# A change to a kernel

A Trainium2 kernel in raw Bass. Each change is traced through the code before it is run; then its result is given, and at the end why.

## The kernel

This version passes the check below. Parts that the changes do not touch are left out, as marked.

~~~python
from contextlib import ExitStack
import numpy as np
import concourse.bass as bass
from concourse import mybir
F32 = mybir.dt.float32
BF16 = mybir.dt.bfloat16
ALU = mybir.AluOpType
ACT = mybir.ActivationFunctionType
AX_X = mybir.AxisListType.X
P = 128
HEADS = 8
HD = P // HEADS
# ... lines 13 to 15 left out
T = 1024
NT = T // P
HALF = 512
TPH = HALF // P
# ... lines 20 to 23 left out
LOW = -1
TERMS = [128, 512, 256, 0, 1, 2, 4, 8, 16, 32, 64, LOW]
NM = len(TERMS)
M_LOW = TERMS.index(LOW)
M_128 = TERMS.index(128)
M_TILES = TERMS.index(512)
M_SHIFT = TERMS.index(1)
SHIFTS = TERMS[M_SHIFT:M_LOW]
NV = M_LOW
SLOTS, QUADS = 3, 4
POOL_PRODUCTS = ((1, 0), (1, 1), (2, 0))
TERM_BUFS = 4
# ... lines 36 to 39 left out
PSA_V_TOK, PSA_FK_TOK, PSA_SCORES, PSA_SCORES_T, PSA_X, PSA_K, PSA_Q, PSA_V = range(8)
PSA_AHEAD = 2 * 4
N_PRODUCTS = (4, 6, 8)
N_SOFTMAX_STEPS = 5
N_CONV_STEPS = 2 * TAPS - 1
N_FRONT = 3
N_HIDDEN = 4
X3, C4, LOGITS = range(N_FRONT)
N_GATE_STEPS = 24
def upto(b, per_batch, n):
# ... lines 50 to 57 stand in the diff
    def __init__(self, sem, per_batch):
        self.sem, self.per_batch = sem, per_batch
    def start(self, eng, b):
        self.eng, self.b, self.n = eng, b, 0
    def __call__(self, ins):
        self.n += 1
        ins.then_inc(self.sem, 1)
        self.eng.wait_ge(self.sem, upto(self.b, self.per_batch, self.n))
    def done(self):
        assert self.n == self.per_batch, (self.n, self.per_batch)
def block_kernel(nc, x, Wqkv, Wo, conv_w, gate_W, W1, b1, W2, b2, Ws1, bs1, Ws2, bs2, route_scale, out):
    B = x.shape[0]
    x_tok = x.rearrange("b (j p) c -> b p j c", p=P)
    out_tok = out.rearrange("b (j p) c -> b p j c", p=P)
    with ExitStack() as ctx:
# ... lines 73 to 81 left out
        head_sel = sb("head_sel", [P, HEADS])
        head_mask = sb("head_mask", [P, P])
        slot_sel = sb("slot_sel", [P, SLOTS, 32])
        ksum_sel = sb("ksum_sel", [P, 32])
        mask = sb("mask", [P, NT, NM, HEADS])
# ... lines 87 to 115 left out
        logit = sb("logit", [P, NT, NM, HEADS])
        top = sb("top", [P, NT, HEADS])
        prob = sb("prob", [P, NT, NM, HEADS])
        den = sb("den", [P, NT, HEADS])
        rden = sb("rden", [P, NT, HEADS])
        zden = sb("zden", [P, NT, HEADS])
        wgt = sb("wgt", [P, NT, NM, HEADS])
# ... lines 123 to 128 left out
        qexp, fqT = sb("qexp", [P, T]), sb("fqT", [P, T])
        ksum = sb("ksum", [P, 1])
        kv = sb("kv", [P, P])
        prods = sb("prods", [P, 2 * QUADS, T])
# ... lines 133 to 137 left out
        low_terms = space[:, n_terms:n_terms + T].rearrange("p (j c) -> p j c", c=P)
# ... lines 139 to 151 left out
        psG = psum("psG", [P, 2, HALF])
        psH = psum("psH", [P, HALF])
        psY = psum("psY", [P, HALF])
        psF = psum("psF", [P, 2, HALF])
# ... lines 156 to 168 left out
        kv_summed, kv_ready = sem("kv_summed"), sem("kv_ready")
        prod_ready, group_summed = sem("prod_ready"), sem("group_summed")
        logit_ready, prob_ready, softmax_step = sem("logit_ready"), sem("prob_ready"), sem("softmax_step")
        v_shifted, low_ready, low_used = sem("v_shifted"), sem("low_ready"), sem("low_used")
        pool_prod_ready = sem("pool_prod_ready")
        terms_ready, terms_summed = sem("terms_ready"), sem("terms_summed")
        conv_step, hT_ready, y_ready, yc_ready = sem("conv_step"), sem("hT_ready"), sem("y_ready"), sem("yc_ready")
        ss2_ready, x2_ready, ss3_ready, xn3_ready = sem("ss2_ready"), sem("x2_ready"), sem("ss3_ready"), sem("xn3_ready")
        front_full, front_free = sem("front_full"), sem("front_free")
        hidden_full, hidden_free = sem("hidden_full"), sem("hidden_free")
        gates_turned = sem("gates_turned")
        gate_spread, gated = sem("gate_spread"), sem("gated")
        gate_step, gT_ready, experts_summed = sem("gate_step"), sem("gT_ready"), sem("experts_summed")
        ss4_ready, out_ready = sem("ss4_ready"), sem("out_ready")
        softmax_chain = Chain(softmax_step, N_SOFTMAX_STEPS)
        conv_chain = Chain(conv_step, N_CONV_STEPS)
        def bank(tile):
            return tile // TPH, bass.ts(tile % TPH, P)
        def product(eng, s, q):
            off = TERMS[SLOTS * q + s]
            t0 = HALF if off == 512 else 0
            return eng.tensor_tensor(prods[:, QUADS * (s % 2) + q, t0:T], qT[:, t0:T],
                                     kT[:, PRE - off + t0:PRE - off + T], ALU.mult)
        def x2_of(u):
# ... lines 193 to 205 stand in the diff
        def _(sp):
            sp.dma_start(x_in[:], x_tok[0]).then_inc(x_in_ld, 16)
            sp.dma_start(wqkv[:], Wqkv).then_inc(wqkv_ld, 16)
            sp.dma_start(cw[:], conv_w).then_inc(conv_ld, 16)
            sp.dma_start(wo[:], Wo).then_inc(wo_ld, 16)
            sp.dma_start(x_res[:], x_tok[0]).then_inc(x_res_ld, 16)
            sp.wait_ge(w_zeroed, 2)
            sp.dma_start(w1[:, 0:EXPERTS * HID].rearrange("d (e h) -> d e h", e=EXPERTS),
                         W1.rearrange("e d h -> d e h")).then_inc(ffn_ld, 16)
# ... lines 215 to 223 left out
            sp.dma_start(rscale[:], route_scale.rearrange("(a n) -> a n", a=1).to_broadcast([P, 1])).then_inc(ffn_ld, 16)
# ... lines 225 to 230 left out
            def shift_v(b):
                sp.wait_ge(psA_free, freed(b, PSA_V_TOK, 1))
                for n, off in enumerate(SHIFTS):
                    sp.dma_start(v_shift[off:P, n], v_tok[0:P - off]).then_inc(v_shifted, 16)
                    sp.dma_start(v_shift[0:off, n, 1:NT], v_tok[P - off:P, 0:NT - 1]).then_inc(v_shifted, 16)
            def store(u):
                sp.wait_ge(out_ready, upto(u, TPH, TPH))
                tiles = slice(u % 2 * TPH, (u % 2 + 1) * TPH)
                sp.dma_start(out_tok[u // 2][:, tiles], y_out[:, tiles]).then_inc(out_stored[u % 2], 16)
            for b in range(B + 1):
                if b < B - 1:
                    load_next(b)
                if b < B:
# ... lines 244 to 246 left out
                if 1 <= b < B:
# ... lines 248 to 250 left out
            store(2 * B - 1)
            for half in range(2):
                sp.wait_ge(out_stored[half], upto(B, N_DMA, 0))
        N_FFN_LD = 16 * 12
        @block.gpsimd
        def _(pool):
# ... lines 257 to 266 left out
            def constants():
                nc.gpsimd.affine_select(out=head_sel[:], in_=head_sel[:], compare_op=ALU.is_ge, fill=0.0, base=0,
                                        pattern=[[-HD, HEADS]], channel_multiplier=1)
                v = head_mask[:].rearrange("p (h d) -> p h d", h=HEADS)
                nc.gpsimd.affine_select(out=v, in_=v, compare_op=ALU.is_ge, fill=0.0, base=0,
                                        pattern=[[-HD, HEADS], [0, HD]], channel_multiplier=1).then_inc(pool_set, 1)
                pool.wait_ge(pool_set, 2)
                nc.gpsimd.affine_select(out=head_sel[:], in_=head_sel[:], compare_op=ALU.is_ge, fill=0.0, base=HD - 1,
                                        pattern=[[HD, HEADS]], channel_multiplier=-1)
                nc.gpsimd.affine_select(out=v, in_=v, compare_op=ALU.is_ge, fill=0.0, base=HD - 1,
                                        pattern=[[HD, HEADS], [0, HD]], channel_multiplier=-1).then_inc(pool_set, 1)
                pool.wait_ge(pool_set, 3)
                for s in range(SLOTS):
                    nc.gpsimd.tensor_copy(slot_sel[:, s, HEADS * s:HEADS * s + HEADS], head_sel[:])
                nc.gpsimd.memset(kT[:, 0:PRE], 0.0)
                nc.gpsimd.memset(vT[:, 0:VPRE], 0.0).then_inc(consts_ready, 1)
            def more_constants():
                for m, off in enumerate(TERMS):
                    v = mask[:, :, m, :]
                    if off == LOW:
                        nc.gpsimd.memset(v, -BIG)
                    else:
                        nc.gpsimd.affine_select(out=v, in_=v, compare_op=ALU.is_ge, fill=-BIG, base=-off,
                                                pattern=[[P, NT], [0, HEADS]], channel_multiplier=1)
                for n, off in enumerate(SHIFTS):
# ... lines 292 to 301 left out
            def rstd_of(var, src, scale, rstd, step, value, cols):
                nc.gpsimd.tensor_scalar(var[:, cols], src, scale, EPS, ALU.mult, ALU.add).then_inc(step, 1)
                pool.wait_ge(step, value)
                return nc.gpsimd.tensor_tensor(rstd[:, cols], var[:, cols], neg_half[:, cols], ALU.pow)
            def ln1(b):
# ... lines 307 to 309 left out
                nc.gpsimd.tensor_scalar(neg_mean[:, b % 3, :], mv[:, :, 0], -1.0, 0.0, ALU.mult, ALU.add)
                rstd_of(var1, mv[:, :, 1], 1.0, rstd1, ln1_step, upto(b, 2, 1), slice(0, NT)).then_inc(ln1_step, 1)
                pool.wait_ge(ln1_step, upto(b, 2, 2))
                nc.gpsimd.tensor_tensor(nmr1[:], neg_mean[:, b % 3, :], rstd1[:], ALU.mult).then_inc(ln1_ready, 1)
            def products(b, slots):
                for s in slots:
                    if s == 1:
                        pool.wait_ge(psA_free, freed(b - 1, PSA_Q, 1))
                        pool.wait_ge(y_ready, upto(b, 2, 0))
                    else:
                        pool.wait_ge(group_summed, upto(b, 2, 1))
                    for q in range(QUADS):
                        if (s, q) in POOL_PRODUCTS:
                            product(nc.gpsimd, s, q).then_inc(pool_prod_ready, 1)
            def conv_start(b):
# ... lines 325 to 327 left out
                else:
                    pool.wait_ge(hT_ready, upto(b, 2, 0))
                conv_chain.start(pool, b)
                conv_chain(nc.gpsimd.tensor_scalar(convT[:], vT[:, VPRE:VPRE + T], cw[:, TAPS - 1:TAPS], 0.0,
                                                   ALU.mult, ALU.add))
            def conv_taps(b, shifts):
                for shift in shifts:
                    conv_chain(nc.gpsimd.tensor_scalar(tapT[:], vT[:, VPRE - shift:VPRE - shift + T],
                                                       cw[:, TAPS - 1 - shift:TAPS - shift], 0.0,
                                                       ALU.mult, ALU.add))
                    conv_chain(nc.gpsimd.tensor_tensor(convT[:], convT[:], tapT[:], ALU.add))
            def ln2(u):
                pool.wait_ge(ss2_ready, u + 1)
                cols = slice(u % 2 * TPH, (u % 2 + 1) * TPH)
                rstd_of(var2, ss2[:, cols], 1.0 / P, rstd2, ln2_step, u + 1, cols).then_inc(ln2_ready, 1)
            def ln3(u):
                pool.wait_ge(ss3_ready, u + 1)
                cols = slice(u % 2 * TPH, (u % 2 + 1) * TPH)
                rstd_of(var3, ss3[:, cols], 1.0 / P, rstd3, ln3_step, upto(u, 2, 1), cols).then_inc(ln3_step, 1)
                pool.wait_ge(ln3_step, upto(u, 2, 2))
                nc.gpsimd.tensor_tensor(nmr3[:, cols], neg_mean[:, u // 2 % 3, cols], rstd3[:, cols],
                                        ALU.mult).then_inc(ln3_ready, 1)
            def ln4(u):
                pool.wait_ge(ss4_ready, u + 1)
                cols = slice(u % 2 * TPH, (u % 2 + 1) * TPH)
                rstd_of(var4, ss4[:, cols], 1.0 / P, rstd4, ln4_step, u + 1, cols).then_inc(ln4_ready, 1)
            ln1(0)
            constants()
            more_constants()
            products(0, (1,))
            for b in range(B + 1):
                attn, ffn, more = b < B, b >= 1, b < B - 1
# ... lines 360 to 369 stand in the diff
                    conv_start(b)
                    conv_taps(b, range(1, TAPS))
                    conv_chain.done()
                if ffn and attn:
                    ln4(u0)
                if attn:
                    ln2(2 * b)
                if more:
# ... lines 378 to 385 stand in the diff
                    ln4(u0)
                    ln4(u1)
        @block.scalar
        def _(act):
            def copy(dst, src):
                return nc.scalar.activation(dst, src, ACT.Copy)
            def evacuate(b, use, half, dst):
                act.wait_ge(psA_full, filled(b, use, half))
                copy(dst, psA[:, half, :]).then_inc(psA_free, 1)
# ... lines 395 to 401 left out
            def keep_normed(b):
                act.wait_ge(yc_ready, upto(b, 2, 0))
                copy(xn_res[:], xn[:]).then_inc(xn_kept, 1)
            def evacuate_x(b):
                for half in range(2):
                    evacuate(b - 1, PSA_X, half, xnT[:, bass.ts(half, HALF)])
# ... lines 408 to 410 left out
            def evacuate_q(b):
                for half in range(2):
                    evacuate(b - 1, PSA_Q, half, qT[:, bass.ts(half, HALF)])
# ... lines 414 to 417 left out
            def features(b):
# ... lines 419 to 422 left out
                act.wait_ge(low_used, b)
                nc.scalar.activation(fqT[:], qT[:], ACT.Relu).then_inc(q_feat, 1)
# ... lines 425 to 431 left out
            def scores(b):
                for half in range(2):
                    evacuate(b, PSA_SCORES, half, scoresT[:, bass.ts(half, HALF)])
            def exponentials(b):
                act.wait_ge(logit_ready, upto(b, 1, 1))
                nc.scalar.activation(prob[:], logit[:], ACT.Exp, scale=float(HD) ** -0.5).then_inc(prob_ready, 1)
            def unit_tiles(u):
                return range(u % 2 * TPH, (u % 2 + 1) * TPH)
            def half_cols(u):
                return bass.ts(u % 2, HALF)
            def norm2(u):
                act.wait_ge(yc_ready, u + 1)
# ... lines 444 to 446 left out
            def norm3_squares(u):
                for n, j in enumerate(unit_tiles(u)):
# ... lines 449 to 458 left out
            def evacuate_x3(u):
                act.wait_ge(front_full, upto(u, N_FRONT, 1))
                copy(x3T[:, half_cols(u)], front(u, X3)).then_inc(front_free, 1)
            def gate_logits(u):
                act.wait_ge(front_full, upto(u, N_FRONT, 2))
                copy(gate_shared[:, half_cols(u)], front(u, C4)).then_inc(front_free, 1)
                act.wait_ge(front_full, upto(u, N_FRONT, 3))
# ... lines 466 to 469 left out
            def hidden(u, chunks):
                if u == 0:
                    act.wait_ge(ffn_ld, N_FFN_LD)
                for c in chunks:
                    act.wait_ge(hidden_full, upto(u, N_HIDDEN, c + 1))
                    nc.scalar.activation(hid[:, c, half_cols(u)], hidden_bank(u, c), ACT.Gelu,
                                         bias=b1c[:, c:c + 1]).then_inc(hidden_free, 1)
# ... lines 477 to 479 left out
            def gates_expert_major(u):
                act.wait_ge(gates_turned, u + 1)
                parts = psG[0:24, 1, :].bitcast(BF16)[:, 0:HALF]
                copy(gT[:], parts).then_inc(gT_ready, 1)
                copy(hid[0:24, 4, half_cols(u)], parts).then_inc(gT_ready, 1)
            def norm4(u):
                act.wait_ge(experts_summed, u + 1)
                y = outputs(u)
                for n, j in enumerate(unit_tiles(u)):
                    last = nc.scalar.activation(squares4[:, j, :], y[:, bass.ts(n, P)], ACT.Square, accum_out=ss4[:, j:j + 1])
# ... lines 490 to 496 left out
            for b in range(B + 1):
                attn, ffn, more = b < B, b >= 1, b < B - 1
                u0, u1 = 2 * b - 2, 2 * b - 1
                if attn:
# ... lines 501 to 504 left out
                    if ffn:
                        evacuate_x3(u0)
                    if ffn:
                        gate_logits(u0)
                    keep_normed(b)
                    if ffn:
# ... lines 511 to 513 left out
                    if ffn:
# ... lines 515 to 517 left out
                        gates_expert_major(u0)
# ... lines 519 to 522 left out
                    if ffn:
                        gate_logits(u1)
                    if more and b:
                        normalise1(b + 1)
                    if ffn:
                        hidden(u1, range(0, 2))
                        norm4(u0)
                    if more:
                        evacuate_x(b + 1)
                    if ffn:
                        hidden(u1, range(2, 4))
                        shared_hidden(u1)
                    if more:
# ... lines 536 to 539 left out
                    if ffn:
                        gates_expert_major(u1)
                    norm2(2 * b)
                    if not more:
# ... lines 544 to 546 left out
                    if more:
                        evacuate_v(b + 1)
                    if more and b:
                        features(b + 1)
                    if more:
# ... lines 552 to 556 left out
                        if ffn:
                            norm4(u1)
                else:
# ... lines 560 to 569 left out
                    gates_expert_major(u0)
                    hidden(u1, range(4))
                    shared_hidden(u1)
                    gates_expert_major(u1)
# ... lines 574 to 576 left out
        def _(dve):
# ... lines 578 to 591 left out
            def centre_weights():
# ... lines 593 to 599 left out
                nc.vector.tensor_scalar(row_mean[:], row_mean[:], 1.0 / P, None, ALU.mult).then_inc(w_means, 1)
                dve.wait_ge(w_means, 2)
                nc.vector.tensor_scalar(wo[:], wo[:], row_mean[:, 0:1], None, ALU.subtract)
                nc.vector.tensor_tensor(w2[:], w2[:], row_mean[:, 1:1 + CH].unsqueeze(2).to_broadcast([P, CH, P]),
                                        ALU.subtract).then_inc(w_centred, 1)
            def key_features(b):
                dve.wait_ge(k_feat, upto(b, 1, 1))
                nc.vector.scalar_tensor_tensor(out=fkT[:], in0=kexp[:], scalar=1.0, in1=fkT[:], op0=ALU.min,
                                               op1=ALU.add, accum_out=ksum[:]).then_inc(fk_ready, 1)
            def query_features(b):
# ... lines 610 to 628 stand in the diff
                pz = psA[:].rearrange("p a (j r) -> p (a j) r", r=P)
                z0 = 32 * (M_LOW // SLOTS) + HEADS * (M_LOW % SLOTS)
                nc.vector.tensor_scalar(zden[:], pz[:, :, z0:z0 + HEADS], 1e-6, None, ALU.add)
                for half in range(2):
                    ins = nc.vector.tensor_tensor(
                        logit[:, half * TPH:(half + 1) * TPH].rearrange("p j (q s) h -> p (j q) (s h)", s=SLOTS),
                        psA[:, half, :].rearrange("p (r c) -> p r c", c=32)[:, :, 0:SLOTS * HEADS],
                        mask[:, half * TPH:(half + 1) * TPH].rearrange("p j (q s) h -> p (j q) (s h)", s=SLOTS),
                        ALU.add)
                    ins.then_inc(scores_read, 1)
                dve.wait_ge(scores_read, upto(b, 2, 2))
                softmax_chain(nc.vector.tensor_reduce(top[:], logit[:].rearrange("p j m h -> p j h m"), AX_X, ALU.max))
                nc.vector.tensor_tensor(logit[:], logit[:], top[:].unsqueeze(2).to_broadcast([P, NT, NM, HEADS]),
                                        ALU.subtract).then_inc(logit_ready, 1)
            def softmax_weights(b):
                dve.wait_ge(prob_ready, upto(b, 1, 1))
                softmax_chain(nc.vector.tensor_reduce(den[:], prob[:].rearrange("p j m h -> p j h m"), AX_X, ALU.add))
                softmax_chain(nc.vector.reciprocal(rden[:], den[:]))
                softmax_chain(nc.vector.tensor_tensor(wgt[:], prob[:],
                                                      rden[:].unsqueeze(2).to_broadcast([P, NT, NM, HEADS]),
                                                      ALU.mult))
# ... lines 650 to 659 stand in the diff
                    dve.wait_ge(v_shifted, upto(b, N_SHIFT_DMA, N_SHIFT_DMA))
                if j >= TERM_BUFS:
                    dve.wait_ge(terms_summed, upto(b, NT, j - TERM_BUFS + 1))
                n = 1 + min(j // 2, 2)
                def term(m0, m1, src):
                    w = wgt[:, j, m0:m1, :].unsqueeze(3).to_broadcast([P, m1 - m0, HEADS, HD])
                    dst = terms[:, j % TERM_BUFS, m0:m1, :].rearrange("p m (h d) -> p m h d", d=HD)
                    return nc.vector.tensor_tensor(dst, src.rearrange("p m (h d) -> p m h d", d=HD), w, ALU.mult)
                if n > 1:
                    term(M_TILES + 3 - n, M_TILES + 3, v_tok[:, j - 2 * (n - 1):j + 1:2, :])
                else:
                    term(M_TILES + 2, M_TILES + 3, v_tok[:, j:j + 1, :])
                beside(0)
                if j >= 1:
                    term(M_128, M_128 + 1, v_tok[:, j - 1:j, :])
                beside(1)
                term(M_SHIFT, M_LOW, v_shift[:, :, j, :]).then_inc(terms_ready, 1)
                beside(2)
            def add_conv(b, half):
                dve.wait_ge(terms_summed, upto(b, NT, TPH * (half + 1)))
                dve.wait_ge(conv_step, upto(b, N_CONV_STEPS, N_CONV_STEPS))
                cols = bass.ts(half, HALF)
                nc.vector.tensor_tensor(hT[:, cols], psH[:], convT[:, cols], ALU.add).then_inc(hT_ready, 1)
            def add_normed(b, half):
                dve.wait_ge(y_ready, upto(b, 2, half + 1))
                dve.wait_ge(xn_kept, upto(b, 1, 1))
# ... lines 686 to 692 stand in the diff
                if 0 < b < B - 1:
                    dve.wait_ge(out_ready, upto(u - 1, TPH, 0))
# ... lines 695 to 700 stand in the diff
                m1, c1, m2, c2, msum, mrec = (t[:] for t in gmax)
                tt, ts, red = nc.vector.tensor_tensor, nc.vector.tensor_scalar, nc.vector.tensor_reduce
                rec, copy = nc.vector.reciprocal, nc.vector.tensor_copy
                def spread(t):
                    return t.unsqueeze(2).to_broadcast(bc)
                for n in steps:
                    if n == 0:
                        dve.wait_ge(front_free, upto(u, N_FRONT, 3))
                    if n or u:
                        dve.wait_ge(gate_step, upto(u, N_GATE_STEPS, n))
                    if n == 0:
                        ins = ts(den_, gexp[:], 1.0, None, ALU.add)
                    elif n == 1:
                        ins = rec(sig, den_)
                    elif n == 2:
                        ins = ts(score, sig, rscale[:], None, ALU.mult)
                    elif n == 3:
                        ins = red(m1, score, AX_X, ALU.max)
                    elif n == 4:
                        ins = tt(eq, score, spread(m1), ALU.is_equal)
                    elif n == 5:
                        ins = tt(cand, eq, first_pref[:], ALU.mult)
                    elif n == 6:
                        ins = red(c1, cand, AX_X, ALU.max)
                    elif n == 7:
                        ins = tt(one1, cand, spread(c1), ALU.is_equal)
                    elif n == 8:
                        ins = nc.vector.scalar_tensor_tensor(out=rest, in0=one1, scalar=-BIG, in1=score,
                                                             op0=ALU.mult, op1=ALU.add)
                    elif n == 9:
                        ins = red(m2, rest, AX_X, ALU.max)
                    elif n == 10:
                        ins = tt(eq, rest, spread(m2), ALU.is_equal)
                    elif n == 11:
                        ins = tt(cand, eq, first_pref[:], ALU.mult)
                    elif n == 12:
                        ins = red(c2, cand, AX_X, ALU.max)
                    elif n == 13:
                        ins = tt(one2, cand, spread(c2), ALU.is_equal)
                    elif n == 14:
                        ins = tt(both, one1, one2, ALU.add)
                    elif n == 15:
                        ins = tt(both, both, score, ALU.mult)
                    elif n == 16:
                        ins = tt(msum, m1, m2, ALU.add)
                    elif n == 17:
                        ins = rec(mrec, msum)
                    elif n == 18:
                        ins = tt(g, both, spread(mrec), ALU.mult)
                    elif n == 19:
# ... lines 751 to 753 left out
                    elif n == 20:
                        ins = tt(rest, g, gparts[:, :, 0, :], ALU.subtract)
                    elif n == 21:
                        ins = copy(gparts[:, :, 1, :], rest)
                    elif n == 22:
                        ins = tt(cand, rest, gparts[:, :, 1, :], ALU.subtract)
                    else:
                        ins = copy(gparts[:, :, 2, :], cand)
                    ins.then_inc(gate_step, 1)
            def gate_hidden(u, chunks):
                cols = bass.ts(u % 2, HALF)
                for c in chunks:
# ... lines 766 to 772 stand in the diff
                for n in range(TPH):
                    j = u % 2 * TPH + n
# ... lines 775 to 780 stand in the diff
            for b in range(B + 1):
                attn, ffn, more = b < B, b >= 1, b < B - 1
                u0, u1 = 2 * b - 2, 2 * b - 1
                if attn:
                    products(b, 0)
                    if b == 0:
                        key_features(0)
                    query_features(b)
                    if more:
                        stats(b + 1)
                if b == 0:
# ... lines 792 to 808 stand in the diff
                    softmax_weights(b)
                    weigh_low(b)
                    for j in range(NT):
                        def two_gate_steps(n):
                            if ffn and j < TPH:
                                gates(u1, range(2 * (3 * j + n), 2 * (3 * j + n + 1)))
                        weigh(b, j, two_gate_steps)
                        if ffn:
                            if j == 3:
                                finish(u0)
# ... lines 819 to 824 left out
                    residual(2 * b)
                    add_conv(b, 1)
                    if more:
                        key_features(b + 1)
                    add_normed(b, 1)
                else:
                    gates(u0, range(0, 24))
                    gates(u1, range(0, 24))
                    gate_hidden(u0, range(0, 4))
                    finish(u0 - 1)
                    gate_hidden(u1, range(0, 4))
                    finish(u0)
                    finish(u1)
        @block.tensor
        def _(pe):
            def claim_psA(b, use, half):
                if use == PSA_X:
                    if b >= 0:
                        pe.wait_ge(scores_read, upto(b, 2, half + 1))
                elif use == PSA_V_TOK:
                    pe.wait_ge(psA_free, freed(b - 1, PSA_V, half))
                else:
                    pe.wait_ge(psA_free, freed(b, use - 1, half))
            def turn(b, use, src, later_half=None):
                for j in range(NT):
                    h, cols = bank(j)
                    if j == TPH and later_half:
                        pe.wait_ge(*later_half)
                    if j % TPH == 0:
                        claim_psA(b, use, h)
                    ins = pe.transpose(psA[:, h, cols], src(j), ident[:])
                    if j % TPH == TPH - 1:
                        ins.then_inc(psA_full, 1)
            def project(b, use, part):
                for half in range(2):
                    claim_psA(b, use, half)
                    pe.matmul(psA[:, half, :], wqkv[:, bass.ts(part, P)], xnT[:, bass.ts(half, HALF)],
# ... lines 862 to 873 left out
            def token_major_fk(b):
                pe.wait_ge(fk_ready, upto(b, 1, 1))
                turn(b, PSA_FK_TOK, lambda j: fkT[:, bass.ts(j, P)])
            def linear_state(b, first):
                if not first:
                    pe.wait_ge(yc_ready, upto(b, 2, 0))
                pe.wait_ge(psA_free, freed(b, PSA_FK_TOK, 1))
                for j in range(NT):
                    ins = pe.matmul(psY[:, 0:P], fk_tok[:, j, :], v_tok[:, j, :], start=(j == 0), stop=(j == NT - 1))
                ins.then_inc(kv_summed, 1)
            def sum_heads(b, s):
                pe.wait_ge(prod_ready, upto(b, N_PRODUCTS[2], N_PRODUCTS[s]))
                if s:
                    pe.wait_ge(pool_prod_ready, upto(b, len(POOL_PRODUCTS), s + 1))
                if s == 2:
                    pe.wait_ge(fq_ready, upto(b, 1, 1))
                    pe.wait_ge(kv_ready, upto(b, 1, 1))
                for half in range(2):
                    if s == 0:
                        claim_psA(b, PSA_SCORES, half)
                    cols = bass.ts(half, HALF)
                    for q in range(QUADS):
                        off = TERMS[SLOTS * q + s]
                        none = off == 512 and half == 0
                        if none:
                            continue
                        low = off == LOW
                        ins = pe.matmul(psA[32 * q:32 * q + 32, half, :], ksum_sel[:] if low else slot_sel[:, s, :],
                                        fqT[:, cols] if low else prods[:, QUADS * (s % 2) + q, cols],
                                        start=(s == 0), stop=(s == 2))
                    if s == 2:
                        ins.then_inc(psA_full, 1)
                if s < 2:
                    ins.then_inc(group_summed, 1)
# ... lines 908 to 923 stand in the diff
                for m in live:
                    ins = pe.matmul(dst, terms[:, j % TERM_BUFS, m, :], ident[:], is_transpose=True,
                                    start=False, stop=(m == live[-1]))
                ins.then_inc(terms_summed, 1)
            def output(b, half):
                pe.wait_ge(hT_ready, upto(b, 2, half + 1))
                if half:
                    pe.wait_ge(yc_ready, upto(b, 2, 1))
                elif b:
                    pe.wait_ge(out_ready, upto(2 * b - 1, TPH, 0))
                for j in range(TPH * half, TPH * (half + 1)):
                    ins = pe.matmul(psY[:, bass.ts(j % TPH, P)], hT[:, bass.ts(j, P)], wo[:], start=True, stop=True)
                ins.then_inc(y_ready, 1)
            def unit_tiles(u):
                return range(u % 2 * TPH, (u % 2 + 1) * TPH)
            def half_cols(u):
                return bass.ts(u % 2, HALF)
            def turn_x3(u):
                if u == 2 * B - 2:
                    pe.wait_ge(hT_ready, 2 * B)
# ... lines 944 to 950 stand in the diff
                ins.then_inc(front_full, 1)
# ... lines 952 to 961 stand in the diff
                pe.wait_ge(front_free, upto(u, N_FRONT, 2))
                for n, j in enumerate(unit_tiles(u)):
                    ins = pe.transpose(front(u, LOGITS)[:, bass.ts(n, EXPERTS)], gate_shared[0:EXPERTS, bass.ts(j, P)],
                                       ident[0:EXPERTS, 0:EXPERTS])
                ins.then_inc(front_full, 1)
            def hidden(u, chunks):
                for c in chunks:
                    if c >= 2 or u >= 2 * B - 2:
                        pe.wait_ge(hidden_free, upto(u, N_HIDDEN, c - 1))
                    else:
# ... lines 972 to 979 stand in the diff
                dst = psG[0:24, 1, :].bitcast(BF16)
                for n in range(TPH):
                    ins = pe.transpose(dst[:, bass.ts(n, P)], gparts[:, n].rearrange("p a e -> p (a e)"), identb[:])
# ... lines 983 to 988 stand in the diff
                        pe.wait_ge(gated, upto(u, 4, c - 1))
                    pe.matmul(psG[:, c % 2, :], gate_sel[:, c, :], gT[:], start=True, stop=True).then_inc(gate_spread, 1)
            def experts_out(u):
                if u >= 2 * B - 3:
# ... lines 993 to 1003 stand in the diff
                pe.wait_ge(gated, upto(u, 4, 4))
                for n, j in enumerate(unit_tiles(u)):
                    for c in range(CH):
                        ins = pe.matmul(dst[:, bass.ts(n, P)], hid[:, c, bass.ts(j, P)], w2[:, c, :],
                                        start=(c == 0), stop=(c == CH - 1))
                ins.then_inc(experts_summed, 1)
            pe.wait_ge(ident_ready, 1)
            pe.wait_ge(wqkv_ld, 16)
            turn_x(0)
            project_k(0)
            project_q(0)
            project_v(0)
            for b in range(B + 1):
                attn, ffn, more = b < B, b >= 1, b < B - 1
                u0, u1 = 2 * b - 2, 2 * b - 1
                if attn:
# ... lines 1020 to 1031 stand in the diff
                        turn_logits(u0)
                    sum_heads(b, 1)
                    if ffn:
                        hidden(u0, range(0, 2))
                    sum_heads(b, 2)
# ... lines 1037 to 1051 stand in the diff
                        project_k(b + 1)
                        project_q(b + 1)
                    if ffn:
                        experts_out(u0)
                    for j in range(NT):
                        if ffn:
# ... lines 1058 to 1064 stand in the diff
                            if j == 1 and b:
                                turn_x(b + 1)
                            if j == 3 and b:
                                project_k(b + 1)
                            if j == 4 and b:
                                project_q(b + 1)
                            if j == 6:
                                project_v(b + 1)
                        sum_terms(b, j)
                        if j == TPH:
                            output(b, 0)
                    output(b, 1)
                    if more:
                        token_major_v(b + 1)
                        token_major_fk(b + 1)
                    if ffn:
                        experts_out(u1)
                else:
                    turn_x3(u0)
                    gate_logits(u0)
                    turn_logits(u0)
                    hidden(u0, range(0, 2))
# ... lines 1087 to 1099 stand in the diff
_INS = ['L0_attn_x', 'L0_attn_Wqkv', 'L0_attn_Wo', 'L0_attn_conv_w', 'L0_ffn_gate_W', 'L0_ffn_W1', 'L0_ffn_b1',
        'L0_ffn_W2', 'L0_ffn_b2', 'L0_ffn_Ws1', 'L0_ffn_bs1', 'L0_ffn_Ws2', 'L0_ffn_bs2', 'L0_ffn_route_scale']
def kernel(**inputs):
    import concourse.bacc as bacc
    from concourse.bass_utils import run_bass_kernel_spmd
    nc = bacc.Bacc("TRN2", target_bir_lowering=False, num_devices=1)
    arrays, args = {}, []
    for name in _INS:
        a = np.ascontiguousarray(inputs[name])
        if a.ndim == 0:
# ... lines 1110 to 1117 left out
~~~

## The check

Each version is built for the chip and then run in the instruction-level simulator with its race detector on. The run must end, and the outputs must be finite and agree with the reference within bounds. A version can fail by a data race, a semaphore race, a deadlock, NaN or inf, wrong values, a read of memory that it has not written, or a refusal by the build. The simulator fills memory that was never written with NaN and refuses most reads of bytes that still belong to an earlier tile.

## Change 1, to the kernel above

~~~diff
--- before.py
+++ after.py
@@ -50,8 +50,8 @@
     return b * per_batch + n
 def filled(b, use, half):
     return upto(b, N_PSA_FULL, PSA_AHEAD + 2 * use + half + 1)
-def psF_fill(u, use):
-    return upto(u // 2, 2 * (N_FRONT + N_HIDDEN) + 1, (N_FRONT + N_HIDDEN) * (u % 2) + use)
+def psF_bank(u, use):
+    return upto(u, N_FRONT + N_HIDDEN, use) % 2
 def freed(b, use, half):
     return upto(b, N_PSA_FREE, PSA_AHEAD + 2 * (use - (use > PSA_SCORES_T)) + half + 1)
 class Chain:
@@ -193,13 +193,13 @@
             return x2[:] if u < 2 * B - 2 else qexp[:].rearrange("p (j c) -> p j c", c=P)
         def front(u, use):
             if u < 2 * B - 2:
-                return psF[:, psF_fill(u, use) % 2, :]
+                return psF[:, psF_bank(u, use), :]
             return psY[:] if use == C4 else psH[:]
         def hidden_bank(u, c):
-            return psF[:, psF_fill(u, N_FRONT + c) % 2, :]
+            return psF[:, psF_bank(u, N_FRONT + c), :]
         def outputs(u):
             if u < 2 * B - 3:
-                return psF[:, psF_fill(u, N_FRONT + N_HIDDEN) % 2, :] if u % 2 else psY[:]
+                return psG[:, 0, :] if u % 2 else psY[:]
             return psA[:, u % 2, :]
         block = ctx.enter_context(nc.Block())
         @block.sync
@@ -360,10 +360,12 @@
                 u0, u1 = 2 * b - 2, 2 * b - 1
                 if ffn:
                     ln2(u1)
+                if attn:
+                    products(b, (2,))
+                if 2 <= b < B:
+                    ln4(u0 - 1)
                 if more:
                     ln1(b + 1)
-                if attn:
-                    products(b, (2,))
                 if ffn and attn:
                     ln3(u1)
                 if attn:
@@ -378,8 +380,6 @@
                     products(b + 1, (1,))
                 if attn:
                     ln3(2 * b)
-                if ffn and more:
-                    ln4(u1)
                 if not attn:
                     ln3(u1)
                     ln4(u0 - 1)
@@ -610,19 +610,22 @@
                 dve.wait_ge(q_feat, upto(b, 1, 1))
                 nc.vector.scalar_tensor_tensor(out=fqT[:], in0=qexp[:], scalar=1.0, in1=fqT[:], op0=ALU.min,
                                                op1=ALU.add).then_inc(fq_ready, 1)
-            def products(b, s):
+            def products(b, s, beside=lambda n: None):
                 if s == 0:
                     dve.wait_ge(psA_free, freed(b - 1, PSA_Q, 1))
                 if s == 2:
                     dve.wait_ge(group_summed, upto(b, 2, 1))
-                for q in range(QUADS):
-                    if TERMS[SLOTS * q + s] != LOW and (s, q) not in POOL_PRODUCTS:
-                        product(nc.vector, s, q).then_inc(prod_ready, 1)
-            def linear_state(b):
+                mine = [q for q in range(QUADS) if TERMS[SLOTS * q + s] != LOW and (s, q) not in POOL_PRODUCTS]
+                for n, q in enumerate(mine):
+                    product(nc.vector, s, q).then_inc(prod_ready, 1)
+                    beside(n)
+            def linear_state(b, beside):
                 dve.wait_ge(fk_ready, upto(b, 1, 1))
                 nc.vector.tensor_scalar(ksum_sel[:, 16:16 + HEADS], head_sel[:], ksum[:], None, ALU.mult)
+                beside(0)
                 dve.wait_ge(kv_summed, upto(b, 1, 1))
                 nc.vector.tensor_tensor(kv[:], psY[:, 0:P], head_mask[:], ALU.mult).then_inc(kv_ready, 1)
+                beside(1)
             def softmax_logits(b):
                 dve.wait_ge(psA_full, filled(b, PSA_SCORES_T, 1))
                 softmax_chain.start(dve, b)
@@ -650,10 +653,12 @@
                 softmax_chain(nc.vector.reciprocal(wgt[:, :, M_LOW, :], zden[:]))
             def weigh_low(b):
                 dve.wait_ge(low_ready, upto(b, 1, 1))
-                w = wgt[:, :, M_LOW, :].unsqueeze(3).to_broadcast([P, NT, HEADS, HD])
-                ins = nc.vector.tensor_tensor(low_terms.rearrange("p j (h d) -> p j h d", d=HD),
-                                              psG[:].rearrange("p a (j h d) -> p (a j) h d", h=HEADS, d=HD),
-                                              w, ALU.mult)
+                for half, src in enumerate((psH, psY)):
+                    tiles = slice(half * TPH, (half + 1) * TPH)
+                    w = wgt[:, tiles, M_LOW, :].unsqueeze(3).to_broadcast([P, TPH, HEADS, HD])
+                    ins = nc.vector.tensor_tensor(low_terms[:, tiles].rearrange("p j (h d) -> p j h d", d=HD),
+                                                  src[:].rearrange("p (j h d) -> p j h d", h=HEADS, d=HD),
+                                                  w, ALU.mult)
                 ins.then_inc(low_used, 1)
             def weigh(b, j, beside):
                 if j == 0:
@@ -686,7 +691,7 @@
                 tiles = slice(half * TPH, (half + 1) * TPH)
                 nc.vector.tensor_tensor(yc[:, tiles, :], psY[:].rearrange("p (j c) -> p j c", c=P),
                                         xn_res[:, tiles, :], ALU.add).then_inc(yc_ready, 1)
-            def residual(u):
+            def residual(u, beside=lambda n: None):
                 b, half = u // 2, u % 2
                 dve.wait_ge(x_res_ld, upto(b, N_DMA, 16))
                 dve.wait_ge(ln2_ready, u + 1)
@@ -695,6 +700,7 @@
                 for j in range(half * TPH, (half + 1) * TPH):
                     nc.vector.scalar_tensor_tensor(out=x2_of(u)[:, j, :], in0=yc[:, j, :], scalar=rstd2[:, j:j + 1],
                                                    in1=x_res[:, j, :], op0=ALU.mult, op1=ALU.add).then_inc(x2_ready, 1)
+                    beside(j % TPH)
             def gates(u, steps):
                 bc = [P, TPH, EXPERTS]
                 den_, sig, score, eq, cand, one1, rest, one2, both, g = (t[:] for t in gtmp)
@@ -766,7 +772,7 @@
                     dve.wait_ge(gate_spread, upto(u, 4, c + 1))
                     nc.vector.tensor_tensor(hid[:, c, cols], hid[:, c, cols], psG[:, c % 2, :],
                                             ALU.mult).then_inc(gated, 1)
-            def finish(u):
+            def finish(u, beside=lambda n: None):
                 if u >= 2:
                     dve.wait_ge(out_stored[u % 2], upto(u // 2, N_DMA, 0))
                 dve.wait_ge(ln4_ready, u + 1)
@@ -775,6 +781,7 @@
                     y = outputs(u)[:, bass.ts(n, P)]
                     nc.vector.scalar_tensor_tensor(out=y_out[:, j, :], in0=y, scalar=rstd4[:, j:j + 1],
                                                    in1=x2_of(u)[:, j, :], op0=ALU.mult, op1=ALU.add).then_inc(out_ready, 1)
+                    beside(n)
             stats(0)
             dve.wait_ge(consts_ready, 1)
             dve.wait_ge(zeros_set, 1)
@@ -792,17 +799,22 @@
                     centre_weights()
                 if attn:
                     products(b, 1)
+                def gate_step_of(u, first):
+                    def beside(n):
+                        if attn and ffn:
+                            gates(u, (first + n,))
+                    return beside
+                if ffn:
+                    residual(u1, gate_step_of(u0, 0))
+                if attn:
+                    products(b, 2, gate_step_of(u0, 4))
+                    linear_state(b, gate_step_of(u0, 6))
                     if b >= 2:
-                        finish(u0 - 1)
-                if ffn:
-                    residual(u1)
-                if attn:
-                    products(b, 2)
-                    linear_state(b)
+                        finish(u0 - 1, gate_step_of(u0, 8))
                     if b == 0:
                         dve.wait_ge(consts_ready, 2)
                     if ffn:
-                        gates(u0, range(0, 24))
+                        gates(u0, range(12 if b >= 2 else 8, 24))
                     softmax_logits(b)
                     if ffn:
                         gate_hidden(u0, range(0, 4))
@@ -908,16 +920,19 @@
             def turn_scores(b):
                 turn(b, PSA_SCORES_T, lambda j: scoresT[:, bass.ts(j, P)])
             def low(b):
+                pe.wait_ge(kv_ready, b + 1)
                 if b:
-                    pe.wait_ge(gated, upto(b, 8, -4))
+                    pe.wait_ge(hT_ready, 2 * b)
                 for j in range(NT):
-                    h, cols = bank(j)
-                    ins = pe.matmul(psG[:, h, cols], fqT[:, bass.ts(j, P)], kv[:], start=True, stop=True)
+                    dst = (psY if j // TPH else psH)[:, bass.ts(j % TPH, P)]
+                    ins = pe.matmul(dst, fqT[:, bass.ts(j, P)], kv[:], start=True, stop=True)
                 ins.then_inc(low_ready, 1)
             def sum_terms(b, j):
                 pe.wait_ge(terms_ready, upto(b, NT, j + 1))
-                if j % TPH == 0 and (b or j):
-                    pe.wait_ge(hT_ready, upto(b, 2, j // TPH))
+                if j == 0:
+                    pe.wait_ge(low_used, b + 1)
+                elif j == TPH:
+                    pe.wait_ge(hT_ready, upto(b, 2, 1))
                 dst = psH[:, bass.ts(j % TPH, P)]
                 pe.matmul(dst, low_terms[:, j, :], ident[:], is_transpose=True, start=True, stop=False)
                 live = [m for m in range(NV) if TERMS[m] < P or TERMS[m] // P <= j]
@@ -944,7 +959,7 @@
                 elif u == 2 * B - 1:
                     pe.wait_ge(front_free, upto(u, N_FRONT, 0))
                 elif u:
-                    pe.wait_ge(hidden_free, upto(u, N_HIDDEN, -(u % 2)))
+                    pe.wait_ge(hidden_free, upto(u, N_HIDDEN, -1))
                 pe.wait_ge(xn3_ready, u + 1)
                 for n, j in enumerate(unit_tiles(u)):
                     ins = pe.transpose(front(u, X3)[:, bass.ts(n, P)], xn3[:, j, :], ident[:])
@@ -952,10 +967,8 @@
             def gate_logits(u):
                 if u == 2 * B - 2:
                     pe.wait_ge(yc_ready, 2 * B)
-                elif u < 2 * B - 2 and u % 2:
+                elif u < 2 * B - 2 and u:
                     pe.wait_ge(hidden_free, upto(u, N_HIDDEN, 0))
-                elif u < 2 * B - 2 and u:
-                    pe.wait_ge(out_ready, upto(u, TPH, 0))
                 pe.wait_ge(front_free, upto(u, N_FRONT, 1))
                 pe.matmul(front(u, C4), w1[:, 4 * P:5 * P], x3T[:, half_cols(u)], start=True, stop=True).then_inc(front_full, 1)
             def turn_logits(u):
@@ -972,8 +985,7 @@
                         pe.wait_ge(front_free, upto(u, N_FRONT, c + 2))
                     pe.matmul(hidden_bank(u, c), w1[:, bass.ts(c, P)], x3T[:, half_cols(u)],
                               start=True, stop=True).then_inc(hidden_full, 1)
-            def gates_expert_major(u, low_of):
-                pe.wait_ge(low_used, low_of + 1)
+            def gates_expert_major(u):
                 if u:
                     pe.wait_ge(gated, upto(u, 4, 0))
                 pe.wait_ge(gate_step, upto(u, N_GATE_STEPS, N_GATE_STEPS))
@@ -983,6 +995,8 @@
                 ins.then_inc(gates_turned, 1)
             def spread_gates(u, chunks):
                 for c in chunks:
+                    if c == 0 and u % 2 == 0 and 0 < u < 2 * B - 2:
+                        pe.wait_ge(out_ready, upto(u, TPH, 0))
                     if c < 2:
                         pe.wait_ge(gT_ready, upto(u, 2, c + 1))
                     else:
@@ -993,11 +1007,8 @@
                     pe.wait_ge(scores_read, 2 * B)
                     if u == 2 * B - 1:
                         pe.wait_ge(out_ready, upto(u - 1, TPH, 0))
-                elif u % 2:
-                    pe.wait_ge(hidden_free, upto(u, N_HIDDEN, 3))
-                else:
-                    pe.wait_ge(kv_ready, u // 2 + 2)
-                    pe.wait_ge(yc_ready, u + 2)
+                elif u % 2 == 0:
+                    pe.wait_ge(low_used, u // 2 + 2)
                 dst = outputs(u)
                 pe.wait_ge(hidden_free, upto(u, N_HIDDEN, 4))
                 pe.wait_ge(gT_ready, upto(u, 2, 2))
@@ -1020,12 +1031,10 @@
                     if b == 0:
                         token_major_v(b)
                         token_major_fk(b)
-                    if ffn:
-                        turn_x3(u0)
-                    if b == 0:
                         pe.wait_ge(consts_ready, 1)
                     sum_heads(b, 0)
                     if ffn:
+                        turn_x3(u0)
                         gate_logits(u0)
                     linear_state(b, b == 0)
                     if ffn:
@@ -1037,15 +1046,15 @@
                     if ffn:
                         hidden(u0, range(2, 4))
                     turn_scores(b)
-                    if ffn:
-                        gates_expert_major(u0, b - 1)
+                    low(b)
+                    if ffn:
                         turn_x3(u1)
+                        gates_expert_major(u0)
                         spread_gates(u0, range(2))
                         gate_logits(u1)
                         spread_gates(u0, range(2, 4))
                         turn_logits(u1)
                         hidden(u1, range(0, 2))
-                    low(b)
                     if b == 0:
                         pe.wait_ge(w_centred, 1)
                         turn_x(b + 1)
@@ -1058,7 +1067,7 @@
                             if j == 2:
                                 hidden(u1, range(2, 4))
                             if j == 4:
-                                gates_expert_major(u1, b)
+                                gates_expert_major(u1)
                             if j in (5, 6):
                                 spread_gates(u1, range(2 * (j - 5), 2 * (j - 4)))
                         if more:
@@ -1087,13 +1096,13 @@
                     turn_x3(u1)
                     gate_logits(u1)
                     turn_logits(u1)
-                    gates_expert_major(u0, b - 1)
+                    gates_expert_major(u0)
                     hidden(u0, range(2, 4))
                     spread_gates(u0, range(0, 2))
                     hidden(u1, range(0, 2))
                     spread_gates(u0, range(2, 4))
                     hidden(u1, range(2, 4))
-                    gates_expert_major(u1, b - 1)
+                    gates_expert_major(u1)
                     spread_gates(u1, range(0, 4))
                     experts_out(u0)
                     experts_out(u1)
~~~

### Trace

1. The diff, in order.
- `psF_bank(u, use)` = (7u+use)%2 replaces `psF_fill`. It touches `front`, `hidden_bank` and `outputs`; odd outputs move from psF to psG bank 0.
- Pool: `products(b,(2,))` goes ahead of `ln1(b+1)`. `ln4(u1)` at the tail becomes `ln4(u0-1)` in the next trip.
- DVE: `products`, `linear_state`, `residual` and `finish` gain `beside`.
- `weigh_low` reads psH and psY in place of psG.
- DVE main loop: `finish(u0-1)` moves from before `residual(u1)` to after `linear_state(b)`. Gate steps of u0 are spread among these calls.
- PE `low` writes psH/psY and waits `kv_ready`, `hT_ready`. `sum_terms` gets a `low_used` wait.
- `turn_x3` and `gate_logits` waits are retuned; `gates_expert_major` loses its `low_used` wait; `spread_gates` gains an `out_ready` wait; `experts_out` waits change.
- PE order: `turn_x3(u0)` after `sum_heads(b,0)`, `low(b)` right after `turn_scores(b)`, `turn_x3(u1)` before `gates_expert_major(u0)`.

2. psF rotation. Fills run 7u (X3), 7u+1 (C4), 7u+2 (LOGITS), 7u+3..7u+6 (hidden), alternating banks. X3 follows fill 7u-2, hidden c=2 of u-1, which needs `hidden_free` 4u-1; the new `upto(u, N_HIDDEN, -1)` is exactly that. C4 follows hidden c=3 and needs 4u, which is `upto(u, N_HIDDEN, 0)`. LOGITS needs `front_free` 3u+1 and waits for 3u+2. Hidden c=2 needs c=0 evacuated, 4u+1, which `c - 1` gives. Every fill of the units below 2B-2 has its wait.

3. psG bank 0 as output of odd u. Does `experts_out(1)` overwrite gate data still being read? `pe.wait_ge(gated, upto(u, 4, 4))` precedes its matmuls. The next write to bank 0 is `spread_gates(2, c=0)`, which waits `out_ready >= 8`, meaning units 0 and 1 are finished. `gates_expert_major(2)` writes bank 1 only. Unit 2B-3 goes to psA, so u=2B-2 needs no such wait. The bank itself is guarded.

4. psH and psY for `low(b)`. The psY reader before it is the kv multiply, covered by `kv_ready >= b+1`. The psH reader before it is `add_conv(b-1,1)`, covered by `hT_ready >= 2b`. Afterwards `sum_terms(b,0)` waits `low_used >= b+1` before touching psH, and `experts_out(u0)` waits `low_used, u // 2 + 2`, which for u0=2b-2 is b+1. For b=0, `output(0,0)` comes after `sum_terms(0,0)` on the same PE queue. `low_used` rides on the second of two DVE multiplies; the Trainium skill describes the VectorE queue as strict FIFO, with the next op not starting until the pipe empties, so the increment also covers the psH read. Shapes are [P,4,8,16] on both sides, with one PSUM input each.

5. Count of interleaved gate steps. `residual` calls `beside(j % TPH)` for 0..3, giving steps 0..3. In `products(b,2)`, TERMS[2]=256 belongs to Pool, TERMS[5]=2 and TERMS[8]=16 are DVE's, and TERMS[11] is LOW; `mine=[1,2]`, steps 4 and 5. `linear_state` gives 6 and 7; `finish` gives 8..11; the rest starts at 12 for b>=2, or at 8 for b=1. No step is missing or doubled, and `prod_ready` still totals 4+2+2=8.

6. Does gate step 0 inside `residual(u1)` wait on something DVE has not fed? It needs `front_free >= 3*u0+3`, hence PE `turn_logits(u0)`. PE reaches this after `sum_heads(b,0)` (fed by `products(b,0)`, already issued) and `linear_state` (`yc_ready >= 2b`, from the previous trip). The ACT calls `evacuate_x3(u0)` and `gate_logits(u0)` are early in its trip; ACT lines 501 to 504 are left out. On the printed lines step 0 can be met.

7. Pool `ln4`: the old set was u1=2b-1 for b=1..B-2; the new one is u0-1=2b-3 for b=2..B-1, the same units. At b=2 the order is ln4(1) then ln4(2), matching `ln4_step`. `ln4(1)` needs `ss4_ready >= 2` from ACT's `norm4(1)` at the end of trip 1, which does not need the moved Pool code.

8. The moved `finish(u0-1)`. What does `residual(u1)` wait for? Its unchanged body holds
`if 0 < b < B - 1: dve.wait_ge(out_ready, upto(u - 1, TPH, 0))`, with `b, half = u // 2, u % 2`.
- Outer b=1: u1=1, local b=0, so the wait is skipped. During trip 1 `finish(0)` at j==3 takes `out_ready` to 4. `residual(2)` has local b=1 and waits 4*(2-1)=4, which is met.
- Outer b=2, B>2: the new order is `products(2,1)`, then `residual(3, ...)`. When B>2, local b=1 satisfies 0<1<B-1, so the wait is for `upto(2, 4, 0)` = 8.

9. Who increments `out_ready`? Among the printed lines only `finish`, four times per unit, on the DVE queue. Before `residual(3)` only `finish(0)` has been issued, so the value is 4. The 8 needs `finish(1)`, which is `finish(u0 - 1)` with u0=2. In the old order it stood before `residual(u1)`; now it follows `residual`, `products(b,2)` and `linear_state` on that same queue. DVE waits at 4 for increments that only its own later instructions make.

10. Is the wait perhaps stricter than needed, or changed by the diff? It guards x2: `x2_of(3)` and `x2_of(1)` are the same x2, tiles 4..7, and `finish(1)` reads it as `in1`. The line lies between the two hunks in `residual` and is unaltered. It therefore holds DVE rather than letting x2 be overwritten.

11. Does B reach 3? The value comes from `x.shape[0]` and is not printed. With B=2, outer b=2 is not attn, local b=1 fails `1 < 1`, and no stall arises. Branches such as `if b >= 2` under `if attn`, `0 < b < B - 1`, and the retuned `2 <= b < B` have any effect only for B of at least 3, so a larger batch is strongly indicated.

12. The others at that point: PE in trip 2 stops at `sum_heads(2,2)`, short of DVE products, and its `spread_gates(2,0)` wait for 8 comes later. Pool and ACT cannot raise `out_ready`, so nothing releases DVE.

13. Weighing: the PSUM reassignment, the bank rotation and the step counts hold. The one fault is DVE waiting on its own later `finish(1)` in trip 2, certain on every schedule once B is at least 3. No race was found before it in trips 0 and 1. The forecast is a hang at `residual(3)`.

Verdict before the run: it deadlocks (chance of passing: 4 in 100).

### Result

The version deadlocked.

~~~text
DeadlockException: Deadlock detected!
simulate(): machine quiescent with 21 timeline(s) still parked — deadlock:
  core 0 I-126: parked on SemWait { wait: SyncWait { sync_type: semaphore, id: 166, ant_name: Some("out_ready"), wait_mode: sem_ge_imm, wait_value: Some(8), wait_reg: None }, receive_overhead_ns: 0 }
  core 0 I-1462: parked on SemWait { wait: SyncWait { sync_type: semaphore, id: 166, ant_name: Some("out_ready"), wait_mode: sem_ge_imm, wait_value: Some(8), wait_reg: None }, receive_overhead_ns: 7 }
  core 0 I-2672: parked on SemWait { wait: SyncWait { sync_type: semaphore, id: 136, ant_name: Some("prod_ready"), wait_mode: sem_ge_imm, wait_value: Some(24), wait_reg: None }, receive_overhead_ns: 12 }
  core 0 I-392: parked on SemWait { wait: SyncWait { sync_type: semaphore, id: 153, ant_name: Some("ss3_ready"), wait_mode: sem_ge_imm, wait_value: Some(4), wait_reg: None }, receive_overhead_ns: 35 }
  core 0 I-784: parked on SemWait { wait: SyncWait { sync_type: semaphore, id: 152, ant_name: Some("x2_ready"), wait_mode: sem_ge_imm, wait_value: Some(13), wait_reg: None }, receive_overhead_ns: 8 }
[cut]
~~~

## Trying a fix

Steps 8 and 9 found it: I-1462 (likely DVE, in `residual(3)`) needs `out_ready` 8, which only the later `finish(1)` supplies. I-784's 13 for `x2_ready` and I-2672's 24 for `prod_ready` follow. `finish` must precede `residual`; the gate steps must be renumbered with it.

~~~diff
--- before.py
+++ after.py
@@ -805,15 +805,16 @@
                             gates(u, (first + n,))
                     return beside
+                first = 4 if b >= 2 else 0
+                if attn and b >= 2:
+                    finish(u0 - 1, gate_step_of(u0, 0))
                 if ffn:
-                    residual(u1, gate_step_of(u0, 0))
+                    residual(u1, gate_step_of(u0, first))
                 if attn:
-                    products(b, 2, gate_step_of(u0, 4))
-                    linear_state(b, gate_step_of(u0, 6))
-                    if b >= 2:
-                        finish(u0 - 1, gate_step_of(u0, 8))
+                    products(b, 2, gate_step_of(u0, first + 4))
+                    linear_state(b, gate_step_of(u0, first + 6))
                     if b == 0:
                         dve.wait_ge(consts_ready, 2)
                     if ffn:
-                        gates(u0, range(12 if b >= 2 else 8, 24))
+                        gates(u0, range(first + 8, 24))
                     softmax_logits(b)
                     if ffn:
~~~

`finish(1)` brings `out_ready` to 8 before `residual(3)` waits. Steps run 0..3, 4..7, 8..9, 10..11, then 12..23; trip 1 keeps its numbering. The new risk is gate step 0 ahead of any `x2_ready` of unit 3. PE parked at `prod_ready` 24 had already passed `hidden(2, range(0, 2))`, which needs `front_free` 9, so that step can start. Left-out lines and a hidden race in later trips remain possible, but a pass is likely. Chance of passing: 88 in 100.

The patched version passed the check.

The pass confirms that `finish(u0 - 1)` ahead of `residual(u1)` cures the hang; the patched version was not run on a chip. All twelve interleaved gate steps stay; only the later place of `finish` is given up. The argument from `front_free` 9 holds on the printed lines. In trip b=B `finish` may stay behind `residual(u1)`, whose local b=B-1 skips the wait.

## Why change 1 failed

The rule comes from the code: one in-order stream cannot pass a wait that only its later instructions satisfy. Before the change, `finish(u0 - 1)` stood ahead of `residual(u1)` on DVE, so its increments came first; the wait itself guards x2 and stays. A chip would hang too; the Trainium skill's page on debugging hangs lists unsatisfiable semaphore waits as a cause. That is not run.

The trace in hindsight. The forecast of the trace was right, and steps 8 and 9 decided it. Step 11 inferred B from the branches, since B is not printed; the parked wait for 8 together with `prod_ready` 24 confirms B of at least 3. Step 12's stop at `sum_heads(2,2)` agrees with the message; it left out SP, whose `store(1)` likely is the second wait for 8. Step 4 overstates with "the next op not starting until the pipe empties": the Trainium skill's VectorE page adds that a next op that is not held starts earlier. The conclusion there on `low_used` had no bearing on the hang. Step 6 noted left-out ACT lines. The counts in steps 2, 5 and 7 recompute correctly; the patched version renumbers those of step 5 and still issues each of the 24 gate steps once.

To carry over. When a block that increments a semaphore is moved later on its own engine, read the unchanged bodies of every call it now follows for a wait on that semaphore, or for one that another engine satisfies only after such a wait. For each trip in which the wait's condition holds, compute its value and compare it with the increments that can still arrive without the moved block.
